# A change to a kernel

A Trainium2 kernel in raw Bass. Each change is traced through the code before it is run; then its result is given, and at the end why.

## The inputs

From the reference program:

~~~python
kernel_name = 'mk_cond_resid_d4_seqx_r2_3bbf1d'
~~~

The reference program's inputs, by name, type and shape:

~~~text
x: float32 [128, 128, 2048]
cond_128: float32 [128, 128]
fside_S_0: float32 [128]
L0_cond_weight: float32 [128, 32, 9]
L0_cond_c_weight: float32 [128, 128]
L1_cond_W0: float32 [128, 128]
L1_cond_b0: float32 [128]
L1_cond_W1: float32 [128, 128]
L1_cond_b1: float32 [128]
L1_cond_W2: float32 [128, 8]
L1_cond_b2: float32 [8]
L1_cond_weight: float32 [8, 128, 128, 1]
L1_cond_bias_k: float32 [8, 128]
L2_cond_weight: float32 [128, 32, 9]
L2_cond_c_weight: float32 [128, 128]
L3_cond_W0: float32 [128, 128]
L3_cond_b0: float32 [128]
L3_cond_W1: float32 [128, 128]
L3_cond_b1: float32 [128]
L3_cond_W2: float32 [128, 8]
L3_cond_b2: float32 [8]
L3_cond_weight: float32 [8, 128, 128, 1]
L3_cond_bias_k: float32 [8, 128]
~~~

## The kernel

This version passes the check below. Parts that the changes do not touch are left out, as marked.

~~~python
from contextlib import ExitStack
import concourse.bass as bass
from concourse import mybir
F32 = mybir.dt.float32
ALU = mybir.AluOpType
ACT = mybir.ActivationFunctionType
AX = mybir.AxisListType
P = 128
GROUPS = 4
CG = P // GROUPS
PH = 4
PAR = 2
BLOCK = PH * PAR
BANK = 512
PB = 2
PRODUCTS = 4
SPREAD = 4
WARMING = 8
EYE_ROW = 1
ONLY_EVEN, BOTH, SIGNED, ONLY_ODD = range(PRODUCTS)
PROD_ORDER = (BOTH, SIGNED, ONLY_EVEN, ONLY_ODD)
A, B_HALF = 0, 1
LOWER, UPPER = slice(0, P // 2), slice(P // 2, P)
LEADING, TRAILING = (0, 1), (2, 3)
CONV_SIGNALS = 8
COPIES = 3
def conditioned_layers(nc, x, wide, bias_k, b2, experts, expert_rows, conv_w, out):
    B, C, L = x.shape
    PAIRS = B // PB
    EXPERTS = bias_k.shape[0]
    R = L // BLOCK
    ROW = R + 1
    XROW = L + BLOCK
    T = PB * ROW
    HALF = PH * T + 1
    SLICE = P * P // PH
    SETS = SLICE // BANK
    LEAD = 2
    assert C == P and B == P and PB * R == BANK and PAR * R == BANK and PAIRS > 4
    mix_dram = [nc.dram_tensor(f"mix_dram{m}", (B, P * P), F32).ap() for m in range(2)]
    with ExitStack() as ctx:
        def sb(name, shape, dtype=F32):
            return ctx.enter_context(nc.sbuf_tensor(name, shape, dtype))
        def sem(name):
            return ctx.enter_context(nc.semaphore(name))
# ... lines 46 to 49 left out
        shared = [sb(f"shared{v}", [P, 2, GROUPS, BANK]) for v in range(2)]
# ... lines 51 to 53 left out
        prod_w = [sb(f"prod_w{v}", [P, PRODUCTS, PH, P]) for v in range(2)]
        bias_table = sb("bias_table", [P, B + 2 * LEAD * PB, 2])
# ... lines 56 to 60 left out
        hid = [{"h": sb(f"h{m}", [P, P]), "h1": sb(f"h1_{m}", [P, P]), "nmax": sb(f"nmax{m}", [P, 1]),
                "exp": sb(f"exp{m}", [P, EXPERTS]), "sum": sb(f"den{m}", [P, 1]), "inv": sb(f"inv{m}", [P, 1]),
                "att": sb(f"att{m}", [P, EXPERTS, SPREAD]), "att_t": sb(f"att_t{m}", [P, B]),
                "beta": sb(f"beta{m}", [P, B])} for m in range(2)]
        psum = ctx.enter_context(nc.psum_tensor("psum", [P, 2, 4, BANK], F32))
# ... lines 66 to 69 left out
        weighted = [early[:, 2 + m].rearrange("p (k o) -> p k o", k=EXPERTS) for m in range(2)]
        centre_taps = [mixw[v][:].rearrange("p b g o -> p (b g o)")[:, 0:BANK].rearrange("p (s c) -> p s c", s=PH)
                       for v in range(2)]
# ... lines 73 to 75 left out
                 outb[:, 0, :], outb[:, 1, :]]
        homes = [h if len(h.shape) == 3 else h.rearrange("p (r c) -> p r c", r=PH) for h in homes]
        AHEAD = 14
        home_of = list(range(10)) + [0, 1, 4, 5, 10, 11]
        LAST_IN_SHARED, LAST_IN_Y, LAST_IN_DIFF = ((6, 7), (10, 11)), ((2, 3), (12, 13)), (8, 9)
        ATT_BANK = ((A, 0), (A, 1))
        wide_at = [0]
        def field(cols):
            wide_at[0] += cols
            return wide_sb[:, wide_at[0] - cols:wide_at[0]]
        emb_sb, eye_sb, small_eye, fside_sb = field(B), field(P), field(CG), field(1)
# ... lines 87 to 91 left out
        small_loaded = sem("small_loaded")
        taps_loaded = [sem(f"taps_loaded{v}") for v in range(2)]
        taps_step = sem("taps_step")
        taps_ready = sem("taps_ready")
        x2_clear = sem("x2_clear")
        edges_clear = sem("edges_clear")
        rows_loaded = [sem(f"rows_loaded{m}") for m in range(2)]
# ... lines 99 to 108 left out
        ctx_pe = sem("ctx_pe")
        beta_ready = sem("beta_ready")
        through_pe = sem("through_pe")
        blended = sem("blended")
        bias_pe = sem("bias_pe")
        bias_ready = sem("bias_ready")
        agg_pe = sem("agg_pe")
        agg_taken = {"act": sem("agg_taken_act"), "dve": sem("agg_taken_dve")}
        agg_stored = [sem(f"agg_stored{j}") for j in range(2 * SETS)]
        picked = sem("picked")
        x_loaded = sem("x_loaded")
        diff_ready = [sem(f"diff_ready{v}") for v in range(2)]
        conv_done = [sem(f"conv_done{v}") for v in range(2)]
        shared_ready = [sem(f"shared_ready{v}") for v in range(2)]
        sums_taken = [sem(f"sums_taken{v}") for v in range(2)]
        y_ready = [sem(f"y_ready{v}") for v in range(2)]
# ... lines 125 to 127 left out
        x2_upper = sem("x2_upper")
        out_upper = sem("out_upper")
        agg_part = sem("agg_part")
        sums_part = sem("sums_part")
        y_part = sem("y_part")
        out_ready = sem("out_ready")
        out_stored = [sem(f"out_stored{b}") for b in range(PB)]
        SMALL_LOADS = 16 * 2
        MIX_LOADS = 16 * PH
        def half_of(j):
            return A if j == 1 else j % 2
        HALVED = (2, 3, 4, 5, 6)
        def taken(j):
            return agg_taken["act"], j + 1
        def upper_taken(j):
            return agg_taken["dve"], HALVED.index(j) + 1
        def same_home_before(j):
            return max(k for k in range(j) if home_of[k] == home_of[j])
        def load_x_on(queue, n):
            for b in range(PB):
                queue.dma_start(xin[:, b * XROW + PH:b * XROW + PH + L], x[PB * n + b]).then_inc(x_loaded, 16)
        def load_mix_on(queue, m, n, home=None):
            home = m if home is None else home
            src = mix_dram[m].rearrange("b (g i o) -> i b g o", g=GROUPS, i=CG)
            for r in range(PH):
                queue.dma_start(mixw[home][CG * r:CG * (r + 1)], src[:, bass.ds(PB * n, PB)]
                                ).then_inc(mix_loaded[home], 16)
        def whole(i):
            return isinstance(i, int)
        def pipeline(eng, step):
            step(0)
            step(1)
            with nc.Fori(2, PAIRS - 2, engines=[eng.engine], hint_back_edge=True) as i:
                step(i)
            for i in range(PAIRS - 2, PAIRS + 2):
                step(i)
        def has_front(i):
            return not (whole(i) and i >= PAIRS)
        def has_middle(i):
            return not (whole(i) and not 1 <= i <= PAIRS)
        def has_back(i):
            return not (whole(i) and i < 2)
        def has_next(i):
            return not (whole(i) and i + 1 >= PAIRS)
        def diff_of(v, kind):
            if v == 0:
                return diff0[:, PROD_ORDER.index(kind)]
            return {BOTH: diff2[:, 0], SIGNED: diff2[:, 1], ONLY_EVEN: diff0[:, 0], ONLY_ODD: diff0[:, 1]}[kind]
        def x2_of(b, phases):
            into = x2[:].rearrange("p (j c) -> p j c", j=PAR)[:, :, 0:PH * T]
            into = into.rearrange("p j (r b m) -> p j r b m", r=PH, b=PB)[:, :, phases, b, 0:R]
            return into, psum[:, b, :, :].rearrange("p r (j m) -> p j r m", j=PAR)[:, :, phases]
        def out_of(b, phases):
            return (outb[:, b, :].rearrange("p (m j r) -> p m j r", j=PAR, r=PH)[:, :, :, phases],
                    psum[:, b, :, :].rearrange("p r (j m) -> p m j r", j=PAR)[:, :, :, phases])
        block = ctx.enter_context(nc.Block())
        @block.sync
        def _(sp):
            def load_taps(v):
                for d, into in enumerate((prod_w[v][:, ONLY_EVEN], centre_taps[v], prod_w[v][:, ONLY_ODD])):
                    sp.dma_start(into, conv_w[v][:, d]).then_inc(taps_loaded[v], 16)
            def load_rows(m):
                sp.wait_ge(rows_clear[m], 1)
                for at, given in ((slice(0, P, SPREAD), slice(0, P // SPREAD)),
                                  (slice(EYE_ROW, P, CG), slice(P // SPREAD, P // SPREAD + PH))):
                    into = rows[m][at, :].rearrange("q (n c) -> q n c", n=SETS)
                    sp.dma_start(into, expert_rows[m][:, given].rearrange("n q c -> q n c")
                                 ).then_inc(rows_loaded[m], 16)
            def columns_of(m, j):
                return mix_dram[m].rearrange("b (r c) -> b r c", r=PH)[:, :, j * BANK:(j + 1) * BANK]
# ... lines 198 to 201 left out
            load_rows(1)
            def store_agg(j):
                m, part = divmod(j, SETS)
                sp.wait_ge(*taken(j))
                if j in HALVED:
                    sp.wait_ge(*upper_taken(j))
                if j == AHEAD:
                    sp.wait_ge(agg_part, 1)
                sp.dma_start(columns_of(m, part), homes[home_of[j]]).then_inc(agg_stored[j], 16)
            for j in range(SETS):
                store_agg(j)
            load_taps(1)
            sp.wait_ge(taps_ready, 1)
            for j in range(SETS):
                sp.wait_ge(agg_stored[j], 16)
            load_mix_on(sp, 0, 0)
            sp.wait_ge(diff_ready[0], PRODUCTS)
            load_x_on(sp, 1)
            for j in range(SETS, AHEAD):
                store_agg(j)
            def step(i):
# ... lines 223 to 225 left out
                if whole(i) and i == 1:
                    for j in range(SETS, 2 * SETS):
                        sp.wait_ge(agg_stored[j], 16)
                    sp.wait_ge(taps_ready, 2)
                    load_mix_on(sp, 1, 0)
                if whole(i) and i == PAIRS:
                    sp.wait_ge(mix_done[0], PB * PAIRS)
# ... lines 233 to 255 left out
        def _(pool):
            pool.memset(rows[1], 0.0).then_inc(rows_clear[1], 1)
            for b in range(PB):
                pool.memset(xin[:, b * XROW:b * XROW + PH], 0.0)
                e = pool.memset(xin[:, b * XROW + PH + L:(b + 1) * XROW], 0.0)
            e.then_inc(edges_clear, 1)
            pool.memset(x2[:], 0.0).then_inc(x2_clear, 1)
            pool.wait_ge(par_loaded, 16)
            step = [0]
            def done(ins):
                step[0] += 1
                ins.then_inc(taps_step, 1)
                pool.wait_ge(taps_step, step[0])
            for v in range(2):
                middle = centre_taps[v]
                w = prod_w[v]
                pool.wait_ge(taps_loaded[v], 16 * 3)
                if v == 1:
                    pool.wait_ge(diff_ready[0], PRODUCTS)
                for s in range(PH):
                    centre = middle[:, s, CG * s:CG * (s + 1)]
                    pool.tensor_tensor(centre, centre, small_eye, ALU.add)
                done(pool.tensor_tensor(w[:, SIGNED], w[:, ONLY_EVEN], w[:, ONLY_ODD], ALU.add))
                pool.tensor_scalar(middle, middle, 0.5, None, ALU.mult)
                done(pool.tensor_scalar(w[:, SIGNED], w[:, SIGNED], 0.5, None, ALU.mult))
                done(pool.tensor_tensor(w[:, BOTH], w[:, SIGNED], middle, ALU.add))
                pool.tensor_tensor(w[:, SIGNED], middle, w[:, SIGNED], ALU.subtract).then_inc(taps_ready, 1)
        @block.tensor
        def _(pe):
            pe.wait_ge(blank, 1)
# ... lines 286 to 303 left out
            def bias_through_experts(m):
                pe.wait_ge(experts_loaded[m], 16)
                for n in range(2):
                    mm = pe.matmul(psum[:, B_HALF, 2 * m + n, :], hid[m]["beta"][:],
                                   expert_sb[m][:, PH * n:PH * (n + 1), :], start=True, stop=True)
                mm.then_inc(through_pe, 1)
# ... lines 310 to 315 left out
                                   hid[m]["att"][:].rearrange("b k f -> b (k f)"), eye_sb,
                                   start=True, stop=True)
                mm.then_inc(mlp_pe, 1)
            def finish_bias(m):
                pe.wait_ge(blended, m + 1)
                into = psum[:, B_HALF, 2 * m, 0:B]
                pe.matmul(into, hid[m]["h"][:], eye_sb, start=True, stop=False)
                pe.matmul(into, eye_sb, hid[m]["beta"][:], start=False, stop=False)
                pe.matmul(into, bias_k_sb[:, m, :], hid[m]["att_t"][0:CG, :], start=False, stop=True
                          ).then_inc(bias_pe, 1)
            def aggregate(m, j, half):
                for r in range(PH):
                    mm = pe.matmul(psum[:, half, r, :], hid[m]["att_t"][CG * r:CG * (r + 1), :],
                                   rows[m][CG * r:CG * (r + 1), j * BANK:(j + 1) * BANK],
                                   start=True, stop=True)
                mm.then_inc(agg_pe, 1)
            pe.wait_ge(att_t_ready, 2)
            pe.wait_ge(rows_loaded[0], 16 * 2)
            aggregate(0, 0, half_of(0))
            bias_through_experts(1)
            pe.wait_ge(*taken(0))
            aggregate(0, 1, half_of(1))
            finish_bias(0)
            finish_bias(1)
            pe.wait_ge(*taken(1))
            aggregate(0, 2, half_of(2))
            pe.wait_ge(bias_ready, 2)
            aggregate(0, 3, half_of(3))
            for j in range(4, AHEAD):
                if j == SETS:
                    pe.wait_ge(rows_loaded[1], 16 * 2)
                pe.wait_ge(*taken(j - 2))
                if j - 2 in HALVED:
                    pe.wait_ge(*upper_taken(j - 2))
                aggregate(j // SETS, j % SETS, half_of(j))
            def nothing():
                pass
            def conv_tile(v, kind, half, s, g, cols, start=False, stop=False):
                at = slice(CG * g, CG * (g + 1))
                moving = diff_of(v, kind).rearrange("p (s b m) -> p s b m", s=PH, b=PB)[at, s, :, 0:R]
                return pe.matmul(psum[cols, half, g, :], prod_w[v][at, kind, s, cols], moving,
                                 start=start, stop=stop, skip_group_check=True)
            def wide_set(v, kind, half, s, groups, start=False, stop=False):
                for g in groups:
                    for cols in (LOWER, UPPER):
                        mm = conv_tile(v, kind, half, s, g, cols, start, stop)
                return mm
            def divided_set(v, s, groups, halves):
                for g in groups:
                    mm = conv_tile(v, ONLY_EVEN, halves[0], s, g, LOWER, stop=s == 1)
                    other = conv_tile(v, ONLY_ODD, halves[1], s + 2, g, UPPER)
                return mm
            def conv(v, n, a_free, b_free, diffs, late, halves=(A, B_HALF), second=nothing, odd=None):
                A, B_HALF = halves
                sem_a, count_a = a_free
                pe.wait_ge(taps_ready, v + 1)
                pe.wait_ge(diff_ready[v], diffs[0])
                pe.wait_ge(sem_a, count_a)
                wide_set(v, BOTH, A, 0, LEADING, start=True)
                late()
                wide_set(v, BOTH, A, 1, LEADING)
                wide_set(v, BOTH, A, 0, TRAILING, start=True)
                second()
                wide_set(v, BOTH, A, 2, LEADING)
                wide_set(v, BOTH, A, 1, TRAILING)
                wide_set(v, BOTH, A, 3, LEADING).then_inc(conv_done[v], 1)
                wide_set(v, BOTH, A, 2, TRAILING)
                sem_b, count_b = b_free
                pe.wait_ge(diff_ready[v], diffs[1])
                pe.wait_ge(sem_b, count_b)
                wide_set(v, SIGNED, B_HALF, 0, LEADING, start=True)
                wide_set(v, BOTH, A, 3, TRAILING).then_inc(conv_done[v], 1)
                for s in range(1, PH):
                    mm = wide_set(v, SIGNED, B_HALF, s, LEADING)
                    if s == PH - 1:
                        mm.then_inc(conv_done[v], 1)
                    wide_set(v, SIGNED, B_HALF, s - 1, TRAILING, start=s == 1)
                pe.wait_ge(diff_ready[v], diffs[2])
                pe.wait_ge(shared_ready[v], COPIES * n + 1)
                wide_set(v, ONLY_EVEN, A, 3, LEADING)
                wide_set(v, SIGNED, B_HALF, 3, TRAILING).then_inc(conv_done[v], 1)
                wide_set(v, ONLY_EVEN, A, 2, LEADING)
                wide_set(v, ONLY_EVEN, A, 3, TRAILING)
                pe.wait_ge(shared_ready[v], COPIES * n + 2)
                if odd is not None:
                    pe.wait_ge(diff_ready[v], odd)
                divided_set(v, 0, LEADING, halves)
                wide_set(v, ONLY_EVEN, A, 2, TRAILING)
                divided_set(v, 1, LEADING, halves).then_inc(conv_done[v], 1)
                pe.wait_ge(shared_ready[v], COPIES * n + 3)
                divided_set(v, 0, TRAILING, halves)
                wide_set(v, ONLY_ODD, B_HALF, 0, LEADING)
                divided_set(v, 1, TRAILING, halves).then_inc(conv_done[v], 1)
                wide_set(v, ONLY_ODD, B_HALF, 1, LEADING, stop=True).then_inc(conv_done[v], 1)
                wide_set(v, ONLY_ODD, B_HALF, 0, TRAILING)
            def conv_tail(v, half=B_HALF):
                wide_set(v, ONLY_ODD, half, 1, TRAILING, stop=True).then_inc(conv_done[v], 1)
            def mix_set(m, half, b, g, rows_at, home=None):
                home = m if home is None else home
                for r in rows_at:
                    at = slice(CG * r, CG * (r + 1))
                    for cols in (LOWER, UPPER):
                        mm = pe.matmul(psum[cols, half, r, :], mixw[home][at, b, g, cols], y[home][at, :, g, b, :],
                                       start=g == 0, stop=g == GROUPS - 1)
                return mm
            def mix(m, n, a_free, a_free_trailing, b_free, late, parts=False):
                if parts:
                    pe.wait_ge(y_part, 2)
                else:
                    pe.wait_ge(y_ready[m], 2 * n + 2)
                pe.wait_ge(mix_loaded[m], MIX_LOADS * (n + 1))
                pe.wait_ge(*a_free)
                mix_set(m, A, 0, 0, LEADING)
                late()
                mix_set(m, A, 0, 1, LEADING)
                pe.wait_ge(*a_free_trailing)
                mix_set(m, A, 0, 0, TRAILING)
                if parts:
                    pe.wait_ge(y_ready[m], 2)
                for g in range(2, GROUPS):
                    mix_set(m, A, 0, g, LEADING)
                    mix_set(m, A, 0, g - 1, TRAILING)
                pe.wait_ge(*b_free)
                mix_set(m, B_HALF, 1, 0, LEADING)
                mix_set(m, A, 0, GROUPS - 1, TRAILING).then_inc(mix_done[m], 1)
                for g in range(1, GROUPS):
                    mix_set(m, B_HALF, 1, g, LEADING)
                    mix_set(m, B_HALF, 1, g - 1, TRAILING)
            def half_mix(b, home, late, second=nothing):
                mix_set(1, b, b, 0, LEADING, home)
                late()
                mix_set(1, b, b, 1, LEADING, home)
                second()
                mix_set(1, b, b, 0, TRAILING, home)
                for g in range(2, GROUPS):
                    mix_set(1, b, b, g, LEADING, home)
                    mix_set(1, b, b, g - 1, TRAILING, home)
            def half_mix_tail(b, home):
                mix_set(1, b, b, GROUPS - 1, TRAILING, home).then_inc(mix_done[1], 1)
            def mix_tail(m):
                mix_set(m, B_HALF, 1, GROUPS - 1, TRAILING).then_inc(mix_done[m], 1)
            def front(i):
                if whole(i) and i == 0:
                    conv(0, 0, taken(AHEAD - 2), taken(AHEAD - 1), (1, 2, 4), nothing)
                else:
                    conv(0, i, (x2_ready, PB * (i - 1) + 1), (x2_ready, PB * (i - 1) + 2),
                         (PRODUCTS * i + (1 if whole(i) and i == 1 else 3),
                          PRODUCTS * i + (2 if whole(i) and i == 1 else 4),
                          PRODUCTS * i + (3 if whole(i) and i == 1 else 4)), lambda: mix_tail(0),
                         odd=PRODUCTS * i + 4 if whole(i) and i == 1 else None)
            def last(i):
                n = i - 2
                if has_front(i):
                    mix(1, n, (sums_taken[0], COPIES * i + 1), (sums_taken[0], COPIES * i + 2),
                        (sums_taken[0], COPIES * i + 3), lambda: conv_tail(0))
            def last_two():
                n = PAIRS - 1
                pe.wait_ge(y_ready[1], 2 * n)
                pe.wait_ge(mix_loaded[1], MIX_LOADS * n)
                pe.wait_ge(x2_ready, PB * PAIRS - 1)
                half_mix(0, 1, lambda: mix_tail(0))
                pe.wait_ge(x2_upper, 1)
                conv(1, n, (x2_ready, PB * PAIRS), (out_ready, PB * (n - 1) + 1),
                     (PRODUCTS * n + 1, PRODUCTS * n + 3, PRODUCTS * n + 4), lambda: half_mix_tail(0, 1),
                     halves=(B_HALF, A), odd=PRODUCTS * n + 5, second=lambda: pe.wait_ge(diff_ready[1], PRODUCTS * n + 2))
                pe.wait_ge(sums_taken[1], COPIES * n + 1)
                half_mix(1, 1, lambda: conv_tail(1, A), lambda: pe.wait_ge(sums_taken[1], COPIES * n + 2))
                pe.wait_ge(y_ready[1], 2 * n + 3)
                pe.wait_ge(mix_loaded[0], MIX_LOADS * (PAIRS + 1))
                half_mix(0, 0, lambda: half_mix_tail(1, 1), lambda: pe.wait_ge(y_ready[1], 2 * n + 4))
                pe.wait_ge(out_ready, PB * n)
                half_mix(1, 0, lambda: half_mix_tail(0, 0))
                half_mix_tail(1, 0)
            def middle(i):
# ... lines 490 to 492 left out
                    conv(1, n, (out_ready, PB * (i - 2) + 1), (out_ready, PB * (i - 2) + 2), diffs,
                         lambda: mix_tail(1))
                else:
                    conv(1, n, (sums_taken[0], COPIES * i + 2), (sums_taken[0], COPIES * i + 3), diffs,
                         lambda: conv_tail(0))
            def first_mix(i):
                if whole(i) and i == 0:
                    mix(0, 0, (agg_part, 1), taken(AHEAD), taken(AHEAD + 1), nothing, parts=True)
                else:
                    mix(0, i, (sums_taken[1], COPIES * (i - 1) + 1), (sums_taken[1], COPIES * (i - 1) + 2),
                        (sums_taken[1], COPIES * (i - 1) + 3), lambda: conv_tail(1))
            def step(i):
                if has_front(i):
                    front(i)
                if whole(i) and i == 0:
                    conv_tail(0)
                    for j in range(AHEAD, 2 * SETS):
                        pe.wait_ge(sums_taken[0], 2 + j - AHEAD)
                        aggregate(j // SETS, j % SETS, half_of(j))
                if whole(i) and i >= PAIRS:
                    if i == PAIRS:
                        last_two()
                    return
# ... lines 516 to 523 left out
        def _(act):
# ... lines 525 to 537 left out
            for m in range(2):
                act.wait_ge(max_ready, 1 + m)
                nc.scalar.activation(hid[m]["exp"][:], psum[:, A, 2 + m, 0:EXPERTS], ACT.Exp, bias=hid[m]["nmax"][:],
                                     accum_out=hid[m]["sum"][:]).then_inc(mlp_act, 1)
            def take_agg(j):
                act.wait_ge(agg_pe, j + 1)
                if 10 <= j < AHEAD:
                    act.wait_ge(agg_stored[same_home_before(j)], 16)
                if j == AHEAD:
                    nc.scalar.copy(homes[home_of[j]][:, 0:2], psum[:, half_of(j), 0:2, :]).then_inc(agg_part, 1)
                    nc.scalar.copy(homes[home_of[j]][:, 2:4], psum[:, half_of(j), 2:4, :]).then_inc(agg_taken["act"], 1)
                    return
                rows_here = slice(0, PH // 2 if j in HALVED else PH)
                nc.scalar.copy(homes[home_of[j]][:, rows_here], psum[:, half_of(j), rows_here, :]
                               ).then_inc(agg_taken["act"], 1)
            for j in range(AHEAD):
                take_agg(j)
            def take_sums(v, n, halves=(A, B_HALF), home=None):
                A, B_HALF = halves
                home = v if home is None else home
                done = CONV_SIGNALS * n
                if not (whole(n) and n == 0):
                    act.wait_ge(y_ready[v], 2 * n)
                else:
                    act.wait_ge(agg_stored[LAST_IN_SHARED[v][0]], 16)
                act.wait_ge(conv_done[v], done + 2)
                nc.scalar.copy(shared[v][:, 0], psum[:, A, :, :]).then_inc(shared_ready[v], 1)
                into = y[home][:].rearrange("p j g b m -> p j g (b m)")
                if whole(n) and n == 0:
                    act.wait_ge(agg_stored[LAST_IN_SHARED[v][1]], 16)
                act.wait_ge(conv_done[v], done + 3)
                nc.scalar.copy(shared[v][:, 1, 0:2], psum[:, B_HALF, 0:2, :]).then_inc(shared_ready[v], 1)
                act.wait_ge(conv_done[v], done + 4)
                nc.scalar.copy(shared[v][:, 1, 2:4], psum[:, B_HALF, 2:4, :]).then_inc(shared_ready[v], 1)
                if whole(n) and n == 0:
                    for j in LAST_IN_Y[v]:
                        act.wait_ge(agg_stored[j], 16)
                act.wait_ge(conv_done[v], done + 5)
                nc.scalar.copy(into[:, 0, 0:2], psum[:, A, 0:2, :]).then_inc(sums_taken[v], 1)
                act.wait_ge(conv_done[v], done + 6)
                nc.scalar.copy(into[:, 0, 2:4], psum[:, A, 2:4, :]).then_inc(sums_taken[v], 1)
                if whole(n) and v == 1 and n == PAIRS - 1:
                    act.wait_ge(conv_done[v], done + 7)
                    nc.scalar.copy(into[:, 1, 0:2], psum[:, B_HALF, 0:2, :]).then_inc(sums_taken[v], 1)
                    act.wait_ge(conv_done[v], done + 8)
                    nc.scalar.copy(into[:, 1, 2:4], psum[:, B_HALF, 2:4, :]).then_inc(sums_taken[v], 1)
                    return
                if whole(n) and v == 0 and n == 0:
                    act.wait_ge(conv_done[v], 7)
                    nc.scalar.copy(into[:, 1, 0:2], psum[:, B_HALF, 0:2, :]).then_inc(sums_part, 1)
                    act.wait_ge(conv_done[v], 8)
                    nc.scalar.copy(into[:, 1, 2:4], psum[:, B_HALF, 2:4, :]).then_inc(sums_taken[v], 1)
                    return
                act.wait_ge(conv_done[v], done + 8)
                nc.scalar.copy(into[:, 1], psum[:, B_HALF, :, :]).then_inc(sums_taken[v], 1)
            def give_out(i, b, phases=slice(0, PH)):
                n = i - 2
                act.wait_ge(mix_done[1], PB * n + b + 1)
                if not (whole(i) and i == 2):
                    act.wait_ge(out_stored[b], 16 * n)
                nc.scalar.activation(*out_of(b, phases), ACT.Identity, bias=bias_now[:, b, 1:2]).then_inc(out_ready, 1)
            def step(i):
# ... lines 600 to 603 left out
                            act.wait_ge(x2_upper, 1)
                    else:
                        act.wait_ge(out_ready, PB * (i - 2))
                act.wait_ge(bias_ready, 2)
                nc.scalar.copy(bias_now[:], bias_table[:, bass.ds(PB * i, (LEAD + 1) * PB), :]).then_inc(picked, 1)
                act.wait_ge(picked, i + 1)
                if has_front(i):
                    take_sums(0, i)
                if whole(i) and i == 0:
                    for j in range(AHEAD, 2 * SETS):
                        take_agg(j)
                if whole(i) and i >= PAIRS:
                    give_out(i, 0)
                    if i == PAIRS:
# ... lines 618 to 640 left out
        def _(dve):
            chain = [0]
            def link(ins):
                chain[0] += 1
                ins.then_inc(dve_step, 1)
                dve.wait_ge(dve_step, chain[0])
            def diff_of_xin(n, kinds):
                dve.wait_ge(x_loaded, 16 * PB * (n + 1))
                eighths = xin[:].rearrange("p (m c) -> p m c", c=BLOCK)
                at = [eighths[:, q // 2:q // 2 + T - 1, PH * (q % 2):PH * (q % 2 + 1)] for q in range(4)]
                make_diffs(0, at, kinds, lambda kind: diff_of(0, kind).rearrange(
                    "p (s c) -> p c s", s=PH)[:, 0:T - 1, :])
            def diff_of_x2(n, kinds):
                dve.wait_ge(x2_ready, PB * (n + 1))
                if whole(n) and n == 0:
                    for j in LAST_IN_DIFF:
                        dve.wait_ge(agg_stored[j], 16)
                size = PH * T - 1
                at = [x2[:, start:start + size] for start in (HALF - 1, 0, HALF, 1)]
                make_diffs(1, at, kinds, lambda kind: diff_of(1, kind)[:, 0:size])
            def make_diffs(v, at, kinds, into):
                for kind in kinds:
                    in0, in1, op = {ONLY_EVEN: (at[0], at[2], ALU.subtract), BOTH: (at[1], at[2], ALU.add),
                                    SIGNED: (at[2], at[1], ALU.subtract), ONLY_ODD: (at[3], at[1], ALU.subtract)}[kind]
                    nc.vector.tensor_tensor(into(kind), in0, in1, op).then_inc(diff_ready[v], 1)
# ... lines 666 to 683 left out
            for m in range(2):
                h = hid[m]
                dve.wait_ge(mlp_act, 5 + m)
                link(nc.vector.reciprocal(h["inv"][:], h["sum"][:]))
                nc.vector.tensor_scalar(h["att"][:, :, 0], h["exp"][:], h["inv"][:], None, ALU.mult).then_inc(att_ready, 1)
            for m in range(2):
                dve.wait_ge(mlp_pe, 7 + m)
                half, bank = ATT_BANK[m]
                nc.vector.tensor_copy(hid[m]["att_t"][:], psum[:, half, bank, 0:B]).then_inc(att_t_ready, 1)
            for m in range(2):
                dve.wait_ge(through_pe, m + 1)
                link(nc.vector.tensor_tensor(
                    weighted[m], psum[:, B_HALF, 2 * m:2 * m + 2, :].rearrange("p n (k o) -> p (n k) o", o=P),
                    hid[m]["att"][:, :, 0:1].to_broadcast([P, EXPERTS, P]), ALU.mult))
                nc.vector.tensor_reduce(hid[m]["h"][:], weighted[m].rearrange("p k o -> p o k"), AX.X, ALU.add
                                        ).then_inc(blended, 1)
            for m in range(2):
                dve.wait_ge(bias_pe, m + 1)
                nc.vector.tensor_copy(bias_table[:, LEAD * PB:LEAD * PB + B, m], psum[:, B_HALF, 2 * m, 0:B]
                                      ).then_inc(bias_ready, 1)
            for j in HALVED:
                dve.wait_ge(agg_pe, j + 1)
                nc.vector.tensor_copy(homes[home_of[j]][:, PH // 2:PH], psum[:, half_of(j), PH // 2:PH, :]
                                      ).then_inc(agg_taken["dve"], 1)
            dve.wait_ge(edges_clear, 1)
            diff_of_xin(0, (BOTH, SIGNED, ONLY_EVEN, ONLY_ODD))
            def outputs(v, n, home=None):
                home = v if home is None else home
                flat = y[home][:].rearrange("p j g b m -> p j (g b m)")
                kept = shared[v][:].rearrange("p j g c -> p j (g c)")
                dve.wait_ge(shared_ready[v], COPIES * n + 3)
                if whole(n) and v == 0 and n == 0:
                    lead, trail = slice(0, GROUPS // 2 * BANK), slice(GROUPS // 2 * BANK, GROUPS * BANK)
                    dve.wait_ge(sums_taken[v], 1)
                    nc.vector.tensor_tensor(flat[:, 0, lead], flat[:, 0, lead], kept[:, 1, lead], ALU.subtract
                                            ).then_inc(y_part, 1)
                    dve.wait_ge(sums_taken[v], 2)
                    nc.vector.tensor_tensor(flat[:, 0, trail], flat[:, 0, trail], kept[:, 1, trail], ALU.subtract
                                            ).then_inc(y_ready[v], 1)
                    dve.wait_ge(sums_part, 1)
                    nc.vector.tensor_tensor(flat[:, 1, lead], flat[:, 1, lead], kept[:, 0, lead], ALU.add
                                            ).then_inc(y_part, 1)
                    dve.wait_ge(sums_taken[v], 3)
                    nc.vector.tensor_tensor(flat[:, 1, trail], flat[:, 1, trail], kept[:, 0, trail], ALU.add
                                            ).then_inc(y_ready[v], 1)
                    return
                if whole(n) and v == 1 and n == PAIRS - 1:
                    mid = GROUPS // 2 * BANK
                    dve.wait_ge(sums_taken[v], COPIES * n + 1)
                    nc.vector.tensor_tensor(flat[:, 0, 0:mid], flat[:, 0, 0:mid], kept[:, 1, 0:mid], ALU.subtract
                                            ).then_inc(y_ready[v], 1)
                    dve.wait_ge(sums_taken[v], COPIES * n + 2)
                    nc.vector.tensor_tensor(flat[:, 0, mid:], flat[:, 0, mid:], kept[:, 1, mid:], ALU.subtract
                                            ).then_inc(y_ready[v], 1)
                    dve.wait_ge(sums_taken[v], COPIES * n + 3)
                    nc.vector.tensor_tensor(flat[:, 1, 0:mid], flat[:, 1, 0:mid], kept[:, 0, 0:mid], ALU.add
                                            ).then_inc(y_ready[v], 1)
                    dve.wait_ge(sums_taken[v], COPIES * n + 4)
                    nc.vector.tensor_tensor(flat[:, 1, mid:], flat[:, 1, mid:], kept[:, 0, mid:], ALU.add
                                            ).then_inc(y_ready[v], 1)
                    return
                dve.wait_ge(sums_taken[v], COPIES * n + 2)
                nc.vector.tensor_tensor(flat[:, 0], flat[:, 0], kept[:, 1], ALU.subtract).then_inc(y_ready[v], 1)
                dve.wait_ge(sums_taken[v], COPIES * n + 3)
                nc.vector.tensor_tensor(flat[:, 1], flat[:, 1], kept[:, 0], ALU.add).then_inc(y_ready[v], 1)
            def last_diffs():
                n = PAIRS - 1
                dve.wait_ge(mix_done[0], PB * PAIRS)
                dve.wait_ge(picked, PAIRS)
                nc.vector.tensor_scalar(*x2_of(1, slice(PH // 2, PH)), bias_now[:, 2 * PB + 1, 0:1], None, ALU.add
                                        ).then_inc(x2_upper, 1)
                dve.wait_ge(x2_ready, PB * PAIRS)
                size, mid = PH * T - 1, PH // 2 * T
                for at in (slice(0, mid), slice(mid, size)):
                    if at.start:
                        dve.wait_ge(x2_upper, 1)
                    nc.vector.tensor_tensor(diff_of(1, BOTH)[:, at], x2[:, at], x2[:, HALF + at.start:HALF + at.stop],
                                            ALU.add).then_inc(diff_ready[1], 1)
                diff_of_x2(n, (SIGNED, ONLY_EVEN, ONLY_ODD))
            def last_out():
                dve.wait_ge(mix_done[1], PB * PAIRS)
                dve.wait_ge(picked, PAIRS + 2)
                dve.wait_ge(out_stored[1], 16 * (PAIRS - 1))
                nc.vector.tensor_scalar(*out_of(1, slice(PH // 2, PH)), bias_now[:, 1, 1:2], None, ALU.add
                                        ).then_inc(out_upper, 1)
# ... lines 769 to 798 left out
def kernel(x, cond_128, fside_S_0, L0_cond_weight, L0_cond_c_weight, L1_cond_W0, L1_cond_b0, L1_cond_W1, L1_cond_b1,
# ... lines 800 to 806 left out
    def give(name, a):
        a = np.ascontiguousarray(a)
        arrays[name] = a
        return nc.dram_tensor(name, a.shape, mybir.dt.from_np(a.dtype), kind="ExternalInput").ap()
# ... lines 811 to 823 left out
    def expert_rows(w, eye):
        w = np.asarray(w)[..., 0].transpose(0, 2, 1)
        w = w.reshape(w.shape[0], 4, 8, -1).transpose(2, 1, 0, 3).reshape(8, 4 * w.shape[0], -1)
        return np.concatenate([w, eye.reshape(4, 8, -1).transpose(1, 0, 2)], axis=1)
    def expert_matrices(w):
        return np.asarray(w)[..., 0].transpose(2, 0, 1)
    def col(a):
        return np.asarray(a).reshape(-1, 1)
# ... lines 832 to 839 left out
    args = {
# ... lines 841 to 849 left out
        "out": nc.dram_tensor("out", x.shape, F32, kind="ExternalOutput").ap(),
# ... lines 851 to 855 left out
~~~

## The check

Each version is built for the chip and then run in the instruction-level simulator with its race detector on. The run must end, and the outputs must be finite and agree with the reference within bounds. A version can fail by a data race, a semaphore race, a deadlock, NaN or inf, wrong values, a read of memory that it has not written, or a refusal by the build. The simulator fills memory that was never written with NaN and refuses most reads of bytes that still belong to an earlier tile.

## Change 1, to the kernel above

~~~diff
--- before.py
+++ after.py
@@ -76,8 +76,8 @@
                  outb[:, 0, :], outb[:, 1, :]]
         homes = [h if len(h.shape) == 3 else h.rearrange("p (r c) -> p r c", r=PH) for h in homes]
         AHEAD = 14
-        home_of = list(range(10)) + [0, 1, 4, 5, 10, 11]
-        LAST_IN_SHARED, LAST_IN_Y, LAST_IN_DIFF = ((6, 7), (10, 11)), ((2, 3), (12, 13)), (8, 9)
+        home_of = [0, 1, 4, 5, 2, 3, 6, 7, 8, 9, 0, 1, 4, 5, 10, 11]
+        LAST_IN_SHARED, LAST_IN_Y, LAST_IN_DIFF = ((6, 7), (10, 11)), ((4, 5), (12, 13)), (8, 9)
         ATT_BANK = ((A, 0), (A, 1))
         wide_at = [0]
         def field(cols):
@@ -92,7 +92,7 @@
         small_loaded = sem("small_loaded")
         taps_loaded = [sem(f"taps_loaded{v}") for v in range(2)]
         taps_step = sem("taps_step")
-        taps_ready = sem("taps_ready")
+        taps_ready = [sem(f"taps_ready{v}") for v in range(2)]
         x2_clear = sem("x2_clear")
         edges_clear = sem("edges_clear")
         rows_loaded = [sem(f"rows_loaded{m}") for m in range(2)]
@@ -109,6 +109,7 @@
         ctx_pe = sem("ctx_pe")
         beta_ready = sem("beta_ready")
         through_pe = sem("through_pe")
+        weighed = sem("weighed")
         blended = sem("blended")
         bias_pe = sem("bias_pe")
         bias_ready = sem("bias_ready")
@@ -128,19 +129,20 @@
         x2_upper = sem("x2_upper")
         out_upper = sem("out_upper")
         agg_part = sem("agg_part")
-        sums_part = sem("sums_part")
         y_part = sem("y_part")
         out_ready = sem("out_ready")
         out_stored = [sem(f"out_stored{b}") for b in range(PB)]
         SMALL_LOADS = 16 * 2
         MIX_LOADS = 16 * PH
         def half_of(j):
-            return A if j == 1 else j % 2
-        HALVED = (2, 3, 4, 5, 6)
+            return j % 2
+        HALVED = tuple(range(1, 9))
         def taken(j):
             return agg_taken["act"], j + 1
         def upper_taken(j):
             return agg_taken["dve"], HALVED.index(j) + 1
+        def sums(v, n, k):
+            return sums_taken[v], COPIES * (n if v else n - 1) + k
         def same_home_before(j):
             return max(k for k in range(j) if home_of[k] == home_of[j])
         def load_x_on(queue, n):
@@ -208,10 +210,12 @@
                 if j == AHEAD:
                     sp.wait_ge(agg_part, 1)
                 sp.dma_start(columns_of(m, part), homes[home_of[j]]).then_inc(agg_stored[j], 16)
-            for j in range(SETS):
+            for j in range(SETS // 2):
                 store_agg(j)
             load_taps(1)
-            sp.wait_ge(taps_ready, 1)
+            for j in range(SETS // 2, SETS):
+                store_agg(j)
+            sp.wait_ge(taps_ready[0], 1)
             for j in range(SETS):
                 sp.wait_ge(agg_stored[j], 16)
             load_mix_on(sp, 0, 0)
@@ -226,7 +230,7 @@
                 if whole(i) and i == 1:
                     for j in range(SETS, 2 * SETS):
                         sp.wait_ge(agg_stored[j], 16)
-                    sp.wait_ge(taps_ready, 2)
+                    sp.wait_ge(taps_ready[1], 1)
                     load_mix_on(sp, 1, 0)
                 if whole(i) and i == PAIRS:
                     sp.wait_ge(mix_done[0], PB * PAIRS)
@@ -266,20 +270,22 @@
                 step[0] += 1
                 ins.then_inc(taps_step, 1)
                 pool.wait_ge(taps_step, step[0])
-            for v in range(2):
-                middle = centre_taps[v]
-                w = prod_w[v]
-                pool.wait_ge(taps_loaded[v], 16 * 3)
-                if v == 1:
-                    pool.wait_ge(diff_ready[0], PRODUCTS)
-                for s in range(PH):
-                    centre = middle[:, s, CG * s:CG * (s + 1)]
-                    pool.tensor_tensor(centre, centre, small_eye, ALU.add)
-                done(pool.tensor_tensor(w[:, SIGNED], w[:, ONLY_EVEN], w[:, ONLY_ODD], ALU.add))
-                pool.tensor_scalar(middle, middle, 0.5, None, ALU.mult)
-                done(pool.tensor_scalar(w[:, SIGNED], w[:, SIGNED], 0.5, None, ALU.mult))
-                done(pool.tensor_tensor(w[:, BOTH], w[:, SIGNED], middle, ALU.add))
-                pool.tensor_tensor(w[:, SIGNED], middle, w[:, SIGNED], ALU.subtract).then_inc(taps_ready, 1)
+            for m in range(2):
+                pool.wait_ge(weighed, m + 1)
+                e = weighted[m]
+                done(pool.tensor_tensor(e[:, 0:4], e[:, 0:4], e[:, 4:8], ALU.add))
+                done(pool.tensor_tensor(e[:, 0:2], e[:, 0:2], e[:, 2:4], ALU.add))
+                pool.tensor_tensor(hid[m]["h"][:], e[:, 0], e[:, 1], ALU.add).then_inc(blended, 1)
+            middle, w = centre_taps[0], prod_w[0]
+            pool.wait_ge(taps_loaded[0], 16 * 3)
+            for s in range(PH):
+                centre = middle[:, s, CG * s:CG * (s + 1)]
+                pool.tensor_tensor(centre, centre, small_eye, ALU.add)
+            done(pool.tensor_tensor(w[:, SIGNED], w[:, ONLY_EVEN], w[:, ONLY_ODD], ALU.add))
+            pool.tensor_scalar(middle, middle, 0.5, None, ALU.mult)
+            done(pool.tensor_scalar(w[:, SIGNED], w[:, SIGNED], 0.5, None, ALU.mult))
+            done(pool.tensor_tensor(w[:, BOTH], w[:, SIGNED], middle, ALU.add))
+            pool.tensor_tensor(w[:, SIGNED], middle, w[:, SIGNED], ALU.subtract).then_inc(taps_ready[0], 1)
         @block.tensor
         def _(pe):
             pe.wait_ge(blank, 1)
@@ -316,9 +322,10 @@
                                    hid[m]["att"][:].rearrange("b k f -> b (k f)"), eye_sb,
                                    start=True, stop=True)
                 mm.then_inc(mlp_pe, 1)
+            bias_through_experts(1)
             def finish_bias(m):
                 pe.wait_ge(blended, m + 1)
-                into = psum[:, B_HALF, 2 * m, 0:B]
+                into = psum[:, A, m, 0:B]
                 pe.matmul(into, hid[m]["h"][:], eye_sb, start=True, stop=False)
                 pe.matmul(into, eye_sb, hid[m]["beta"][:], start=False, stop=False)
                 pe.matmul(into, bias_k_sb[:, m, :], hid[m]["att_t"][0:CG, :], start=False, stop=True
@@ -332,16 +339,9 @@
             pe.wait_ge(att_t_ready, 2)
             pe.wait_ge(rows_loaded[0], 16 * 2)
             aggregate(0, 0, half_of(0))
-            bias_through_experts(1)
-            pe.wait_ge(*taken(0))
+            pe.wait_ge(weighed, 2)
             aggregate(0, 1, half_of(1))
-            finish_bias(0)
-            finish_bias(1)
-            pe.wait_ge(*taken(1))
-            aggregate(0, 2, half_of(2))
-            pe.wait_ge(bias_ready, 2)
-            aggregate(0, 3, half_of(3))
-            for j in range(4, AHEAD):
+            for j in range(2, AHEAD):
                 if j == SETS:
                     pe.wait_ge(rows_loaded[1], 16 * 2)
                 pe.wait_ge(*taken(j - 2))
@@ -368,7 +368,7 @@
             def conv(v, n, a_free, b_free, diffs, late, halves=(A, B_HALF), second=nothing, odd=None):
                 A, B_HALF = halves
                 sem_a, count_a = a_free
-                pe.wait_ge(taps_ready, v + 1)
+                pe.wait_ge(taps_ready[v], 1)
                 pe.wait_ge(diff_ready[v], diffs[0])
                 pe.wait_ge(sem_a, count_a)
                 wide_set(v, BOTH, A, 0, LEADING, start=True)
@@ -466,8 +466,7 @@
             def last(i):
                 n = i - 2
                 if has_front(i):
-                    mix(1, n, (sums_taken[0], COPIES * i + 1), (sums_taken[0], COPIES * i + 2),
-                        (sums_taken[0], COPIES * i + 3), lambda: conv_tail(0))
+                    mix(1, n, sums(0, i, 1), sums(0, i, 2), sums(0, i, 3), lambda: conv_tail(0))
             def last_two():
                 n = PAIRS - 1
                 pe.wait_ge(y_ready[1], 2 * n)
@@ -493,7 +492,7 @@
                     conv(1, n, (out_ready, PB * (i - 2) + 1), (out_ready, PB * (i - 2) + 2), diffs,
                          lambda: mix_tail(1))
                 else:
-                    conv(1, n, (sums_taken[0], COPIES * i + 2), (sums_taken[0], COPIES * i + 3), diffs,
+                    conv(1, n, sums(0, i, 2), sums(0, i, 3), diffs,
                          lambda: conv_tail(0))
             def first_mix(i):
                 if whole(i) and i == 0:
@@ -507,8 +506,13 @@
                 if whole(i) and i == 0:
                     conv_tail(0)
                     for j in range(AHEAD, 2 * SETS):
-                        pe.wait_ge(sums_taken[0], 2 + j - AHEAD)
+                        pe.wait_ge(y_part, 1 + j - AHEAD)
+                        pe.wait_ge(y_ready[0], 1 + j - AHEAD)
                         aggregate(j // SETS, j % SETS, half_of(j))
+                    pe.wait_ge(agg_part, 1)
+                    for m in range(2):
+                        finish_bias(m)
+                    pe.wait_ge(bias_ready, 2)
                 if whole(i) and i >= PAIRS:
                     if i == PAIRS:
                         last_two()
@@ -543,6 +547,8 @@
                 act.wait_ge(agg_pe, j + 1)
                 if 10 <= j < AHEAD:
                     act.wait_ge(agg_stored[same_home_before(j)], 16)
+                if j == LAST_IN_Y[0][1]:
+                    act.wait_ge(blended, 2)
                 if j == AHEAD:
                     nc.scalar.copy(homes[home_of[j]][:, 0:2], psum[:, half_of(j), 0:2, :]).then_inc(agg_part, 1)
                     nc.scalar.copy(homes[home_of[j]][:, 2:4], psum[:, half_of(j), 2:4, :]).then_inc(agg_taken["act"], 1)
@@ -569,6 +575,8 @@
                 nc.scalar.copy(shared[v][:, 1, 0:2], psum[:, B_HALF, 0:2, :]).then_inc(shared_ready[v], 1)
                 act.wait_ge(conv_done[v], done + 4)
                 nc.scalar.copy(shared[v][:, 1, 2:4], psum[:, B_HALF, 2:4, :]).then_inc(shared_ready[v], 1)
+                if whole(n) and v == 0 and n == 0:
+                    return
                 if whole(n) and n == 0:
                     for j in LAST_IN_Y[v]:
                         act.wait_ge(agg_stored[j], 16)
@@ -580,12 +588,6 @@
                     act.wait_ge(conv_done[v], done + 7)
                     nc.scalar.copy(into[:, 1, 0:2], psum[:, B_HALF, 0:2, :]).then_inc(sums_taken[v], 1)
                     act.wait_ge(conv_done[v], done + 8)
-                    nc.scalar.copy(into[:, 1, 2:4], psum[:, B_HALF, 2:4, :]).then_inc(sums_taken[v], 1)
-                    return
-                if whole(n) and v == 0 and n == 0:
-                    act.wait_ge(conv_done[v], 7)
-                    nc.scalar.copy(into[:, 1, 0:2], psum[:, B_HALF, 0:2, :]).then_inc(sums_part, 1)
-                    act.wait_ge(conv_done[v], 8)
                     nc.scalar.copy(into[:, 1, 2:4], psum[:, B_HALF, 2:4, :]).then_inc(sums_taken[v], 1)
                     return
                 act.wait_ge(conv_done[v], done + 8)
@@ -604,14 +606,19 @@
                             act.wait_ge(x2_upper, 1)
                     else:
                         act.wait_ge(out_ready, PB * (i - 2))
-                act.wait_ge(bias_ready, 2)
+                if whole(i) and i == 0:
+                    take_sums(0, 0)
+                    take_agg(AHEAD)
+                    for m in range(2):
+                        act.wait_ge(bias_pe, m + 1)
+                        nc.scalar.copy(bias_table[:, LEAD * PB:LEAD * PB + B, m], psum[:, A, m, 0:B]
+                                       ).then_inc(bias_ready, 1)
+                    take_agg(AHEAD + 1)
+                    act.wait_ge(bias_ready, 2)
                 nc.scalar.copy(bias_now[:], bias_table[:, bass.ds(PB * i, (LEAD + 1) * PB), :]).then_inc(picked, 1)
                 act.wait_ge(picked, i + 1)
-                if has_front(i):
+                if has_front(i) and not (whole(i) and i == 0):
                     take_sums(0, i)
-                if whole(i) and i == 0:
-                    for j in range(AHEAD, 2 * SETS):
-                        take_agg(j)
                 if whole(i) and i >= PAIRS:
                     give_out(i, 0)
                     if i == PAIRS:
@@ -692,40 +699,42 @@
                 nc.vector.tensor_copy(hid[m]["att_t"][:], psum[:, half, bank, 0:B]).then_inc(att_t_ready, 1)
             for m in range(2):
                 dve.wait_ge(through_pe, m + 1)
-                link(nc.vector.tensor_tensor(
+                nc.vector.tensor_tensor(
                     weighted[m], psum[:, B_HALF, 2 * m:2 * m + 2, :].rearrange("p n (k o) -> p (n k) o", o=P),
-                    hid[m]["att"][:, :, 0:1].to_broadcast([P, EXPERTS, P]), ALU.mult))
-                nc.vector.tensor_reduce(hid[m]["h"][:], weighted[m].rearrange("p k o -> p o k"), AX.X, ALU.add
-                                        ).then_inc(blended, 1)
-            for m in range(2):
-                dve.wait_ge(bias_pe, m + 1)
-                nc.vector.tensor_copy(bias_table[:, LEAD * PB:LEAD * PB + B, m], psum[:, B_HALF, 2 * m, 0:B]
-                                      ).then_inc(bias_ready, 1)
+                    hid[m]["att"][:, :, 0:1].to_broadcast([P, EXPERTS, P]), ALU.mult).then_inc(weighed, 1)
             for j in HALVED:
                 dve.wait_ge(agg_pe, j + 1)
+                if j == LAST_IN_Y[0][1]:
+                    dve.wait_ge(blended, 2)
                 nc.vector.tensor_copy(homes[home_of[j]][:, PH // 2:PH], psum[:, half_of(j), PH // 2:PH, :]
                                       ).then_inc(agg_taken["dve"], 1)
             dve.wait_ge(edges_clear, 1)
             diff_of_xin(0, (BOTH, SIGNED, ONLY_EVEN, ONLY_ODD))
+            middle, w = centre_taps[1], prod_w[1]
+            dve.wait_ge(taps_loaded[1], 16 * 3)
+            link(nc.vector.tensor_tensor(w[:, SIGNED], w[:, ONLY_EVEN], w[:, ONLY_ODD], ALU.add))
+            for s in range(PH):
+                centre = middle[:, s, CG * s:CG * (s + 1)]
+                e = nc.vector.tensor_tensor(centre, centre, small_eye, ALU.add)
+            link(e)
+            link(nc.vector.tensor_tensor(w[:, BOTH], w[:, SIGNED], middle, ALU.add))
+            link(nc.vector.tensor_scalar(w[:, BOTH], w[:, BOTH], 0.5, None, ALU.mult))
+            nc.vector.tensor_tensor(w[:, SIGNED], middle, w[:, BOTH], ALU.subtract).then_inc(taps_ready[1], 1)
             def outputs(v, n, home=None):
                 home = v if home is None else home
                 flat = y[home][:].rearrange("p j g b m -> p j (g b m)")
                 kept = shared[v][:].rearrange("p j g c -> p j (g c)")
                 dve.wait_ge(shared_ready[v], COPIES * n + 3)
                 if whole(n) and v == 0 and n == 0:
-                    lead, trail = slice(0, GROUPS // 2 * BANK), slice(GROUPS // 2 * BANK, GROUPS * BANK)
-                    dve.wait_ge(sums_taken[v], 1)
-                    nc.vector.tensor_tensor(flat[:, 0, lead], flat[:, 0, lead], kept[:, 1, lead], ALU.subtract
-                                            ).then_inc(y_part, 1)
-                    dve.wait_ge(sums_taken[v], 2)
-                    nc.vector.tensor_tensor(flat[:, 0, trail], flat[:, 0, trail], kept[:, 1, trail], ALU.subtract
-                                            ).then_inc(y_ready[v], 1)
-                    dve.wait_ge(sums_part, 1)
-                    nc.vector.tensor_tensor(flat[:, 1, lead], flat[:, 1, lead], kept[:, 0, lead], ALU.add
-                                            ).then_inc(y_part, 1)
-                    dve.wait_ge(sums_taken[v], 3)
-                    nc.vector.tensor_tensor(flat[:, 1, trail], flat[:, 1, trail], kept[:, 0, trail], ALU.add
-                                            ).then_inc(y_ready[v], 1)
+                    for j in LAST_IN_Y[0]:
+                        dve.wait_ge(agg_stored[j], 16)
+                    for half, parity, op in ((A, 0, ALU.subtract), (B_HALF, 1, ALU.add)):
+                        for part, made in enumerate((y_part, y_ready[0])):
+                            at = slice(GROUPS // 2 * part, GROUPS // 2 * (part + 1))
+                            dve.wait_ge(conv_done[0], 5 + 2 * parity + part)
+                            nc.vector.tensor_tensor(
+                                y[0][:, parity].rearrange("p g b m -> p g (b m)")[:, at], psum[:, half, at, :],
+                                shared[0][:, 1 - parity, at], op).then_inc(made, 1)
                     return
                 if whole(n) and v == 1 and n == PAIRS - 1:
                     mid = GROUPS // 2 * BANK
@@ -742,9 +751,9 @@
                     nc.vector.tensor_tensor(flat[:, 1, mid:], flat[:, 1, mid:], kept[:, 0, mid:], ALU.add
                                             ).then_inc(y_ready[v], 1)
                     return
-                dve.wait_ge(sums_taken[v], COPIES * n + 2)
+                dve.wait_ge(*sums(v, n, 2))
                 nc.vector.tensor_tensor(flat[:, 0], flat[:, 0], kept[:, 1], ALU.subtract).then_inc(y_ready[v], 1)
-                dve.wait_ge(sums_taken[v], COPIES * n + 3)
+                dve.wait_ge(*sums(v, n, 3))
                 nc.vector.tensor_tensor(flat[:, 1], flat[:, 1], kept[:, 0], ALU.add).then_inc(y_ready[v], 1)
             def last_diffs():
                 n = PAIRS - 1
~~~

### Trace

1. The hunks in order.
- `home_of` is permuted: j=2,3 go to homes 4,5, j=4,5 to homes 2,3, j=6..9 to homes 6..9. `LAST_IN_Y[0]` becomes (4,5).
- `taps_ready` becomes two semaphores, `weighed` is new and `sums_part` is gone.
- `half_of` is plain parity, `HALVED` is 1..8, and `sums()` shifts v=0 by one pair.
- Sync: `load_taps(1)` moves to after four stores.
- Pool: it sums `weighted` into `h` and makes only tap set 0.
- PE: `bias_through_experts(1)` is early. `finish_bias` uses `psum[:, A, m]` and runs after aggregate 15. Aggregates 1..3 have new waits.
- ACT: guard on `blended` at j=5, shortened `take_sums(0,0)`, and the bias copies.
- DVE: guard at j=5, tap set 1, and `outputs(0,0)` straight from PSUM.

2. Does the permutation keep each home safe? Homes 0,1 are used by j=0,1,10,11. Homes 4,5 are used by 2,3,12,13, homes 2,3 by 4,5, homes 10,11 by 14,15. `same_home_before(12)` gives 2 and `same_home_before(13)` gives 3. ACT waits for `agg_stored` of each before it overwrites. The last users are then (6,7) and (10,11) for shared, (4,5) and (12,13) for y, and (8,9) for diff. These equal the three constants.

3. Are aggregates ordered against PSUM reads? Aggregate 0 takes half A after `att_t_ready` 2, which covers A banks 0,1. A banks 2,3 were read by the Exp, which comes before `att_ready`. Aggregate 1 takes half B, where DVE read banks 0..3 for both `weighted`; `pe.wait_ge(weighed, 2)` covers it. Aggregate 2 waits `taken(0)`, with 0 not halved. Aggregate 3 waits `taken(1)` = 2 and `upper_taken(1)` = 1. Aggregate 10 waits `taken(8)` = 9 and the upper count 8. Aggregate 13 waits `taken(11)`. ACT takes banks 0,1 and DVE banks 2,3 of one half, so they do not meet in a bank.

4. The early `bias_through_experts(1)` writes B banks 2,3 before the `att_t_ready` wait. DVE reads `att_t` from A banks 0,1, so these differ. Whether an earlier reader of B 2,3 or a late `beta` exists lies in left-out lines of the tensor and vector blocks; nothing printed reads B 2,3 there.

5. `weighted` on Pool: DVE writes `early[:, 2 + m]` and increments `weighed`; Pool waits m+1. The tree is 8 to 4 to 2 to 1. Is k equal to 8? `expert_rows` fills P // SPREAD = 32 rows of 4 per expert, so EXPERTS is 8 and no expert is dropped. Each in-place stage is followed by `done`, and each Pool core stays on its own partitions. All operands are SBUF. The last add increments `blended`.

6. Who overwrites `early`? Its definition is left out. Both ACT and DVE wait `blended` 2 at j=5, home 3. That fits `early[:, 2:4]` being the second half of y[0]. The unguarded case is j=4, home 2, and j=2,3 in homes 4,5. The old code first wrote home 2 at j=2, only after `finish_bias(1)` had waited for `blended`. Sizes fit: 2 x 1024 floats are one home of 4 x 512. The printed lines show no overlap with home 2.

7. Can the guard deadlock? `blended` depends on Pool, which depends on `weighed` 2, which DVE issues before its HALVED loop. PE gave `through_pe` 2 before aggregate 0. There is no cycle.

8. Tap set 1 loads after `store_agg(3)`. Its targets are `prod_w[1]` and `mixw[1]`, neither printed as a home. `taken(3)` follows every expert matmul on PE. DVE waits `taps_loaded[1]` 48 after its diffs, and sync issues those loads without needing diffs. The arithmetic is S=E+O, M=centre, BOTH=0.5(S+M), SIGNED=M-0.5(S+M)=0.5(M-S). The old form gave 0.5M-0.5S, the same value. Each dependent step is linked; `link(e)` follows the last centre add. The Trainium skill's VectorE page says that the DRAIN does not make a same-engine read after write safe and that a semaphore removes the stale read. The linked last add gives that, the queue being strict FIFO for the three disjoint adds in front. `small_eye` was loaded long before, in the wide table that fed the PE results DVE has awaited.

9. `taps_ready[0]` has one Pool increment and `taps_ready[1]` one DVE increment. All three printed wait sites use value 1 of their own semaphore, so no mixed increments can satisfy them. `load_mix_on` 0 and 1 overwrite the centre taps only after the final subtract.

10. `outputs(0,0)`: DVE waits `shared_ready[0]` 3, `agg_stored[4]` and `[5]`, then `conv_done[0]` 5, 6, 7, 8 for (A lead), (A trail), (B lead), (B trail). In `conv`, signal 5 follows `divided_set(v,1,LEADING)`, 6 the trailing one, 7 the odd leading set and 8 `conv_tail`. After 5 PE writes only A banks 2,3 and half B, so DVE on A 0,1 has no bank partner. Shapes are [P,2,512] on all three operands, one of them in PSUM, which is legal. Parity 0 subtracts `shared[:,1]` and parity 1 adds `shared[:,0]`, as before.

11. Aggregate 14 waits `y_part` 1 and `y_ready[0]` 1: all of A read. Aggregate 15 waits 2 and 2: all of B read. DVE does not wait on those aggregates. The first mix still finds `y_part` 2 and `y_ready` 2.

12. Bias at the end: PE waits `agg_part` 1, so A banks 0,1 are copied. `finish_bias(0)` writes A 0 and `finish_bias(1)` A 1, while ACT may still copy A 2,3: other banks. ACT then copies bank m after `bias_pe` m+1. PE waits `bias_ready` 2 before mix writes A 0,1. ACT does not need aggregate 15 for this, and PE issued 15 earlier. ACT itself waits `bias_ready` 2 before reading `bias_table`. `h`, `beta` and `att_t` are own tensors in the printed list; where `bias_k_sb` lives is left out.

13. ACT order: `take_sums(0,0)` returns after `shared_ready` 3, with signals 2, 3, 4. PE's later waits in conv need `shared_ready` 1..3 only. Then `take_agg(14)`, bias, `take_agg(15)`. Nothing circular appears.

14. Counts of `sums_taken[0]`: pair 0 now gives none. Pair 1 gives 1..3. `sums(0,1,2)` = 2 and `sums(0,1,3)` = 3. A middle pair i=5 ends at 15, `sums(0,5,3)` = 15. DVE for n=1 waits 2 and 3. v=1 keeps 3n+k. `last_two` uses v=1 only. Every printed v=0 use is converted.

15. Does ACT for n=1 overwrite y[0] while mix 0 reads it? It waits `conv_done[0]` 13, which PE issues after the first mix and its tail. `shared[0]` is guarded by `y_ready[0]` 2, which DVE's last direct subtraction or addition now gives.

16. Weighing: no fault follows from the printed lines. The riskiest access is the first reuse of home 3 over the bytes Pool still sums, closed by `act.wait_ge(blended, 2)` and its DVE twin. The remaining doubt is aliasing in left-out declarations, for homes 2, 4, 5 and `bias_k_sb`. The forecast is a pass.

Verdict before the run: it passes the check (chance of passing: 80 in 100).

### Result

The version passed the check. It also gave the right result on a Trainium2 chip.

## Why change 1 passed

A near version failed with a semaphore race:

~~~text
SemaphoreRace: DVE (I-2826) increments semaphore 105:taps_ready from 1 to 2 and is not ordered after SP (I-95)'s wait for it >= 1, which can be met by Pool (I-298) (incremented it to 1) and also by this update: on hardware the wait may pass after either.
~~~

From that version to this one:

~~~diff
--- before.py
+++ after.py
@@ -93,5 +93,5 @@
         taps_loaded = [sem(f"taps_loaded{v}") for v in range(2)]
         taps_step = sem("taps_step")
-        taps_ready = sem("taps_ready")
+        taps_ready = [sem(f"taps_ready{v}") for v in range(2)]
         x2_clear = sem("x2_clear")
         edges_clear = sem("edges_clear")
@@ -216,5 +216,5 @@
             for j in range(SETS // 2, SETS):
                 store_agg(j)
-            sp.wait_ge(taps_ready, 1)
+            sp.wait_ge(taps_ready[0], 1)
             for j in range(SETS):
                 sp.wait_ge(agg_stored[j], 16)
@@ -231,5 +231,5 @@
                     for j in range(SETS, 2 * SETS):
                         sp.wait_ge(agg_stored[j], 16)
-                    sp.wait_ge(taps_ready, 2)
+                    sp.wait_ge(taps_ready[1], 1)
                     load_mix_on(sp, 1, 0)
                 if whole(i) and i == PAIRS:
@@ -286,5 +286,5 @@
             done(pool.tensor_scalar(w[:, SIGNED], w[:, SIGNED], 0.5, None, ALU.mult))
             done(pool.tensor_tensor(w[:, BOTH], w[:, SIGNED], middle, ALU.add))
-            pool.tensor_tensor(w[:, SIGNED], middle, w[:, SIGNED], ALU.subtract).then_inc(taps_ready, 1)
+            pool.tensor_tensor(w[:, SIGNED], middle, w[:, SIGNED], ALU.subtract).then_inc(taps_ready[0], 1)
         @block.tensor
         def _(pe):
@@ -369,5 +369,5 @@
                 A, B_HALF = halves
                 sem_a, count_a = a_free
-                pe.wait_ge(taps_ready, v + 1)
+                pe.wait_ge(taps_ready[v], 1)
                 pe.wait_ge(diff_ready[v], diffs[0])
                 pe.wait_ge(sem_a, count_a)
@@ -720,5 +720,5 @@
             link(nc.vector.tensor_tensor(w[:, BOTH], w[:, SIGNED], middle, ALU.add))
             link(nc.vector.tensor_scalar(w[:, BOTH], w[:, BOTH], 0.5, None, ALU.mult))
-            nc.vector.tensor_tensor(w[:, SIGNED], middle, w[:, BOTH], ALU.subtract).then_inc(taps_ready, 1)
+            nc.vector.tensor_tensor(w[:, SIGNED], middle, w[:, BOTH], ALU.subtract).then_inc(taps_ready[1], 1)
             def outputs(v, n, home=None):
                 home = v if home is None else home
~~~

The easiest place to break was the second tap set moving from Pool to DVE. Before the change Pool made both sets in order, so its first increment had to be the first count of `taps_ready`. DVE now waits for `taps_loaded[1]` and its own earlier work, but never for Pool's tap set 0.

In the near version both engines incremented one semaphore. The message names DVE (I-2826) raising it from 1 to 2 unordered after SP (I-95)'s wait for >= 1, which Pool (I-298) or DVE could meet. That wait precedes `load_mix_on(sp, 0, 0)`, which overwrites `centre_taps[0]`, still Pool's operand if DVE came first. PE's wait for set 0 had the same count. Whether DVE would ever finish first on a chip is not run.

Here `taps_ready = [sem(f"taps_ready{v}") for v in range(2)]` gives each set one producer: Pool's subtract increments `taps_ready[0]`, DVE's increments `taps_ready[1]`, and each wait asks for 1. The rule behind the message: a wait must not be one that another increment can also meet, if that increment is ordered neither after the wait nor after the increments it counts.

The trace in hindsight. The forecast was right. Step 9 decided it: one Pool increment, one DVE increment, and three printed wait sites, each for value 1 of its own semaphore. Steps 4, 6 and 12 rested partly on left-out lines: earlier readers of B banks 2 and 3, where `early` lies, and where `bias_k_sb` lies. Step 6 inferred the layout from the `blended` guard. The simulator pass settles those doubts for the checker; on a chip, the result shown is one correct outcome, which the trace could not have known.

To carry over. When a change moves one of two increments of a shared semaphore to another engine, check whether a wait for the lower count can now be met by either; one engine's program order no longer separates them.
